# A change to a kernel

A Trainium2 kernel in Tile for eight cores. Each change is traced through the code before it is run; then its result is given, and at the end why.

## The inputs

From the reference program:

~~~python
kernel_name = 'mk_seq_preln_d1_jaxref_r4_848234'
_drawn_inputs = setup_float32
def setup_float32(seed: int=0):
    np.random.seed(seed)
    _w = jnp.asarray
    def _L0_attn_setup():
        import jax, jax.numpy as jnp
        import numpy as np
        N_EMBD = 256
        N_HEAD = 16
        HEAD_DIM = N_EMBD // N_HEAD
        LATENT_DIM = N_EMBD // 2
        B, T = (4, 512)
        key = jax.random.key(0)
        ks = jax.random.split(key, 5)
        def init(k, fan_in, fan_out):
            bound = 1.0 / np.sqrt(fan_in)
            return jax.random.uniform(k, (fan_in, fan_out), jnp.float32, -bound, bound)
        return {'x': jax.random.normal(ks[0], (B, T, N_EMBD), jnp.float32), 'Wc_down': init(ks[1], N_EMBD, LATENT_DIM), 'Wq_up': init(ks[2], LATENT_DIM, N_EMBD), 'Wkv_up': init(ks[3], LATENT_DIM, 2 * HEAD_DIM), 'Wc_proj': init(ks[4], N_EMBD, N_EMBD)}
    _L0_attn_in = _L0_attn_setup()
    def _L0_ffn_setup():
        import jax, jax.numpy as jnp
        import numpy as np
        B, S, N_EMBD = (4, 1024, 256)
        HIDDEN = 4 * N_EMBD
        M_BITS_FC = 3
        M_BITS_PROJ = 3
        BLOCK_K = 32
        def block_quant(v, m_bits, bk):
            *lead, K = v.shape
            vb = v.reshape(*lead, K // bk, bk)
            amax = jnp.max(jnp.abs(vb), axis=-1, keepdims=True)
            tiny = jnp.asarray(2.0 ** (-126), v.dtype)
            e = jnp.floor(jnp.log2(jnp.maximum(amax, tiny)))
            scale = jnp.exp2(e - m_bits)
            q = jnp.round(vb / scale) * scale
            q = vb + jax.lax.stop_gradient(q - vb)
            return q.reshape(v.shape)
        def lowprec_linear(x, w, b, m_bits, bk):
            xq = block_quant(x, m_bits, bk)
            wq = block_quant(w, m_bits, bk)
            return jnp.einsum('bsk,nk->bsn', xq, wq) + b
        key = jax.random.key(0)
        k0, k1, k2 = jax.random.split(key, 3)
        x = jax.random.normal(k0, (B, S, N_EMBD), jnp.float32)
        w_fc = jax.random.normal(k1, (HIDDEN, N_EMBD), jnp.float32) * (1.0 / np.sqrt(N_EMBD))
        b_fc = jnp.zeros((HIDDEN,), jnp.float32)
        w_proj = jax.random.normal(k2, (N_EMBD, HIDDEN), jnp.float32) * (1.0 / np.sqrt(HIDDEN))
        b_proj = jnp.zeros((N_EMBD,), jnp.float32)
        return {'x': x, 'w_fc': w_fc, 'b_fc': b_fc, 'w_proj': w_proj, 'b_proj': b_proj}
    _L0_ffn_in = _L0_ffn_setup()
    _d = {'L0_attn_x': _L0_attn_in['x'], 'L0_attn_Wc_down': _L0_attn_in['Wc_down'], 'L0_attn_Wq_up': _L0_attn_in['Wq_up'], 'L0_attn_Wkv_up': _L0_attn_in['Wkv_up'], 'L0_attn_Wc_proj': _L0_attn_in['Wc_proj'], 'L0_ffn_w_fc': _L0_ffn_in['w_fc'], 'L0_ffn_b_fc': _L0_ffn_in['b_fc'], 'L0_ffn_w_proj': _L0_ffn_in['w_proj'], 'L0_ffn_b_proj': _L0_ffn_in['b_proj']}
    _x0 = _d['L0_attn_x']
    _d['L0_attn_x'] = jax.random.normal(jax.random.fold_in(jax.random.key(0), 1), (8, 1024, 256), dtype=_x0.dtype)
    del _x0
    return _d
def setup_float32(seed=0):
    import zlib
    import numpy as np
    out = dict(_drawn_inputs(seed))
    spreads = {'L0_ffn_b_fc': (0.0, 0.1), 'L0_ffn_b_proj': (0.0, 0.1)}
    factors = {}
    for name, (base, spread) in spreads.items():
        noise = np.random.default_rng([zlib.crc32(name.encode()), seed]).standard_normal(out[name].shape)
        drawn = base * np.exp(spread * noise) if base else spread * noise
        out[name] = jnp.asarray(drawn.astype(out[name].dtype))
    for name, factor in factors.items():
        out[name] = (out[name] * factor).astype(out[name].dtype)
    return out
def setup_inputs():
    return {k: jnp.asarray(v).astype(jnp.bfloat16) for k, v in setup_float32(0).items()}
~~~

## The kernel

This version passes the check below.

~~~python
from concourse import mybir
from concourse.masks import make_identity
F32 = mybir.dt.float32
BF = mybir.dt.bfloat16
I32 = mybir.dt.int32
ACT = mybir.ActivationFunctionType
ALU = mybir.AluOpType
AX = mybir.AxisListType
T = 1024
C = 256
NT = 8
H = 16
HID = 1024
def input_shard_spec():
    return {"L0_attn_x": (("core_a", "core_b", "hbm"), None, None)}
def kernel(tc, ins, outs):
    nc = tc.nc
    V, S, G, PE = nc.vector, nc.scalar, nc.gpsimd, nc.tensor
    x = ins["L0_attn_x"][0]
    wc, wq, wkv, wp = (ins["L0_attn_" + n] for n in ("Wc_down", "Wq_up", "Wkv_up", "Wc_proj"))
    wfc, bfc, wpr, bpr = (ins["L0_ffn_" + n] for n in ("w_fc", "b_fc", "w_proj", "b_proj"))
    out = outs[0]
    with (
        tc.sbuf_pool(name="const", bufs=1) as cst,
        tc.sbuf_pool(name="work", bufs=2) as wk,
        tc.sbuf_pool(name="prob", bufs=6) as pp,
        tc.psum_pool(name="big", bufs=2) as psb,
        tc.psum_pool(name="avp", bufs=1) as psa,
        tc.psum_pool(name="misc", bufs=3) as psm,
    ):
        x_sb = cst.tile([128, NT, C], BF, name="x_sb")
        xr = x.rearrange("(i p) c -> p i c", p=128)
        nc.sync.dma_start(out=x_sb[:, 0:1], in_=xr[:, 0:1])
        wc_sb = cst.tile([128, 2, 128], BF, name="wc_sb")
        nc.scalar.dma_start(out=wc_sb[:], in_=wc[:, :].rearrange("(k p) l -> p k l", p=128))
        wq_sb = cst.tile([128, 256], BF, name="wq_sb")
        nc.scalar.dma_start(out=wq_sb[:], in_=wq[:, :])
        wkv_sb = cst.tile([128, 32], BF, name="wkv_sb")
        nc.sync.dma_start(out=wkv_sb[:], in_=wkv[:, :])
        nc.sync.dma_start(out=x_sb[:, 1:4], in_=xr[:, 1:4])
        nc.sync.dma_start(out=x_sb[:, 4:8], in_=xr[:, 4:8])
        wp_sb = cst.tile([128, 2, 256], BF, name="wp_sb")
        nc.scalar.dma_start(out=wp_sb[:], in_=wp[:, :].rearrange("(k p) c -> p k c", p=128))
        wfc_sb = cst.tile([128, 8, 256], BF, name="wfc_sb")
        nc.sync.dma_start(out=wfc_sb[:], in_=wfc[:, :].rearrange("(n p) k -> p n k", p=128))
        wpr_sb = cst.tile([128, 2, 1024], BF, name="wpr_sb")
        nc.sync.dma_start(out=wpr_sb[:], in_=wpr[:, :].rearrange("(n p) k -> p n k", p=128))
        bfc_sb = cst.tile([1, HID], BF, name="bfc_sb")
        nc.scalar.dma_start(out=bfc_sb[:], in_=bfc[:].unsqueeze(0))
        bpr_sb = cst.tile([128, C], BF, name="bpr_sb")
        nc.scalar.dma_start(out=bpr_sb[:], in_=bpr[:].unsqueeze(0).to_broadcast([128, C]))
        idn = cst.tile([128, 128], BF, name="idn")
        make_identity(nc, idn[:])
        nidn = cst.tile([128, 128], BF, name="nidn")
        V.tensor_scalar(nidn[:], idn[:], -1.0, None, op0=ALU.mult)
        ones = cst.tile([1, 128], BF, name="ones")
        V.memset(ones[:], 1.0)
        sel = cst.tile([1, 4, 32], BF, name="sel")
        V.memset(sel[:], 0.0)
        V.memset(sel[:, :, 16:17], 1.0)
        wq_pad = cst.tile([128, 16, 32], BF, name="wq_pad")
        V.memset(wq_pad[:], 0.0)
        V.tensor_copy(wq_pad[:, :, 0:16], wq_sb[:].rearrange("p (h d) -> p h d", d=16))
        wk_pad = cst.tile([128, 4, 32], BF, name="wk_pad")
        V.memset(wk_pad[:], 0.0)
        V.tensor_copy(wk_pad[:, :, 0:16], wkv_sb[:, 0:16].unsqueeze(1).to_broadcast([128, 4, 16]))
        qT = cst.tile([128, NT, 4, 128], BF, name="qT")
        kT = cst.tile([128, NT, 128], BF, name="kT")
        v_ext = cst.tile([128, NT, 17], BF, name="v_ext")
        V.memset(v_ext[:, :, 16:17], 1.0)
        latT = cst.tile([128, NT, 128], BF, name="latT")
        obuf = cst.tile([128, NT, C], BF, name="obuf")
        every = cst.tile([128, 8, NT, C], BF, name="every")
        def rstd_of(mv, n, tag):
            v = wk.tile([128, n], F32, name=f"v{tag}")
            V.tensor_scalar(v[:], mv[:, :, 1], 1e-5, None, op0=ALU.add)
            sh = wk.tile([128, n], I32, name=f"sh{tag}")
            V.tensor_scalar(sh[:], v[:].bitcast(I32), 1, None, op0=ALU.logical_shift_right)
            y0 = wk.tile([128, n], I32, name=f"y0{tag}")
            V.tensor_scalar(y0[:], sh[:], -1.0, float(0x5F3759DF), op0=ALU.mult, op1=ALU.add)
            w = y0[:].bitcast(F32)
            for it, c in enumerate((3.0, 12.0, 768.0)):
                t = wk.tile([128, n], F32, name=f"t{it}{tag}")
                V.tensor_tensor(out=t[:], in0=w, in1=w, op=ALU.mult)
                V.tensor_tensor(out=t[:], in0=t[:], in1=v[:], op=ALU.mult)
                w2 = wk.tile([128, n], F32, name=f"w{it}{tag}")
                V.scalar_tensor_tensor(out=w2[:], in0=t[:], scalar=c, in1=w, op0=ALU.subtract, op1=ALU.mult)
                w = w2[:]
            r = wk.tile([128, n], F32, name=f"r{tag}")
            V.tensor_scalar(r[:], w, -1.0 / 8192.0, None, op0=ALU.mult)
            return r
        def magic(am, n, tag):
            e = wk.tile([128, n], I32, name=f"e{tag}")
            V.tensor_scalar(e[:], am.bitcast(I32), 0x7F800000, None, op0=ALU.bitwise_and)
            cm = wk.tile([128, n], BF, name=f"cm{tag}")
            V.tensor_scalar(cm[:], e[:].bitcast(F32), 2.0 ** -126, 24.0, op0=ALU.max, op1=ALU.mult)
            return cm
        def quantT(ps, z, cm, b0, nb):
            for b in range(nb):
                o = ps[:, b * 128:(b + 1) * 128]
                PE.matmul(o, lhsT=z[:, (b0 + b) * 128:(b0 + b + 1) * 128], rhs=idn[:], start=True, stop=False, skip_group_check=True)
                for q in range(4):
                    PE.matmul(o[32 * q:32 * q + 32, :], lhsT=cm[:, 4 * (b0 + b) + q:4 * (b0 + b) + q + 1].to_broadcast([128, 32]),
                              rhs=nidn[:], start=False, stop=True, skip_group_check=True, tile_position=(0, 32 * q))
        def qkv(i):
            st = wk.tile([128, 6], F32, name="st1")
            V.bn_stats(out=st[:], in_=x_sb[:, i])
            mv = wk.tile([128, 1, 2], F32, name="mv1")
            V.bn_aggr(out=mv[:, 0], in_=st[:])
            r = rstd_of(mv, 1, "l1")
            xn = wk.tile([128, C], BF, name="xn")
            V.tensor_scalar(xn[:], x_sb[:, i], mv[:, 0, 0:1], r[:], op0=ALU.subtract, op1=ALU.mult)
            tp = psm.tile([128, 2, 128], BF, name="tp", tag="m")
            for k in range(2):
                PE.transpose(tp[:, k], xn[:, k * 128:(k + 1) * 128], idn[:])
            xnT = wk.tile([128, 2, 128], BF, name="xnT")
            V.tensor_copy(xnT[:], tp[:])
            lp = psm.tile([128, 128], F32, name="lp", tag="m")
            for k in range(2):
                PE.matmul(lp[:], lhsT=wc_sb[:, k], rhs=xnT[:, k], start=(k == 0), stop=(k == 1))
            V.tensor_copy(latT[:, i], lp[:])
            kp = psm.tile([128, 256], F32, name="kp", tag="m")
            PE.matmul(kp[:, 0:128], lhsT=wk_pad[:].rearrange("p g d -> p (g d)"), rhs=latT[:, i], start=True, stop=False)
            PE.matmul(kp[:, 0:128], lhsT=sel[:].rearrange("p g d -> p (g d)"), rhs=ones[:], start=False, stop=True)
            V.tensor_copy(kT[:, i], kp[:, 0:128])
            vp = psm.tile([128, 16], F32, name="vp", tag="m")
            PE.matmul(vp[:], lhsT=latT[:, i], rhs=wkv_sb[:, 16:32], start=True, stop=True)
            V.tensor_copy(v_ext[:, i, 0:16], vp[:])
            qp = psm.tile([128, 4, 128], F32, name="qp", tag="m")
            for a in range(4):
                PE.matmul(qp[:, a], lhsT=wq_pad[:, 4 * a:4 * a + 4].rearrange("p g d -> p (g d)"), rhs=latT[:, i], start=True, stop=True)
            V.tensor_copy(qT[:, i], qp[:])
        w1T = cst.tile([128, 2, HID], BF, name="w1T")
        w2T = cst.tile([128, 8, C], BF, name="w2T")
        def quant_weights():
            for (w, nr, nk, dst) in ((wfc_sb, 8, 256, w1T), (wpr_sb, 2, 1024, w2T)):
                nb = nk // 32
                for r in range(nr):
                    am = wk.tile([128, nb], F32, name=f"wam{nk}")
                    V.tensor_reduce(am[:], w[:, r].rearrange("p (b k) -> p b k", k=32), axis=AX.X, op=ALU.max, apply_absolute_value=True)
                    cm = magic(am[:], nb, f"w{nk}")
                    z = wk.tile([128, nk], BF, name=f"wz{nk}")
                    G.tensor_tensor(out=z[:].rearrange("p (b k) -> p b k", k=32), in0=w[:, r].rearrange("p (b k) -> p b k", k=32),
                                    in1=cm[:].unsqueeze(2).to_broadcast([128, nb, 32]), op=ALU.add)
                    for b0 in range(0, nk // 128, 4):
                        nbk = min(4, nk // 128)
                        ps = psm.tile([128, nbk * 128], F32, name="wps", tag="m")
                        quantT(ps[:], z[:], cm, b0, nbk)
                        V.tensor_copy(dst[:, b0:b0 + nbk, r * 128:(r + 1) * 128], ps[:].rearrange("p (b n) -> p b n", n=128))
        def attn(i):
            av = psa.tile([128, H, 17], F32, name="av")
            first = True
            js = [i] + list(range(i))
            for j in js:
                for half in range(2):
                    sp = psb.tile([128, 2, 512], F32, name="sp", tag="b")
                    for gb in range(2):
                        g = 2 * half + gb
                        PE.matmul(sp[:, gb], lhsT=kT[32 * g:32 * g + 17, j], rhs=qT[32 * g:32 * g + 17, i], start=True, stop=True,
                                  tile_position=(32 * g, 0))
                    p = pp.tile([128, 2, 4, 128], BF, name="p")
                    S.activation(p[:].rearrange("p g a t -> p (g a t)"), sp[:].rearrange("p g n -> p (g n)"), ACT.Exp, scale=0.25)
                    if j == i:
                        pf = p[:].rearrange("p g a t -> p (g a) t")
                        G.affine_select(out=pf, in_=pf, pattern=[[0, 8], [1, 128]], compare_op=ALU.is_ge, fill=0.0, base=0, channel_multiplier=-1)
                    for gb in range(2):
                        for a in range(4):
                            h = 4 * a + 2 * half + gb
                            PE.matmul(av[:, h], lhsT=p[:, gb, a], rhs=v_ext[:, j], start=first, stop=(j == js[-1]), skip_group_check=True)
                            first = False
            return av
        def mid(i, av):
            rc = wk.tile([128, H], F32, name="rc")
            V.reciprocal(rc[:], av[:, :, 16])
            y = wk.tile([128, H, 16], BF, name="y")
            V.tensor_tensor(out=y[:], in0=av[:, :, 0:16], in1=rc[:].unsqueeze(2).to_broadcast([128, H, 16]), op=ALU.mult)
            yf = y[:].rearrange("p h d -> p (h d)")
            tp = psm.tile([128, 2, 128], BF, name="tpy", tag="m")
            for k in range(2):
                PE.transpose(tp[:, k], yf[:, k * 128:(k + 1) * 128], idn[:])
            yT = wk.tile([128, 2, 128], BF, name="yT")
            V.tensor_copy(yT[:], tp[:])
            op = psm.tile([128, C], F32, name="op", tag="m")
            for k in range(2):
                PE.matmul(op[:], lhsT=yT[:, k], rhs=wp_sb[:, k], start=(k == 0), stop=(k == 1))
            x1 = wk.tile([128, C], F32, name="x1", bufs=8)
            V.tensor_tensor(out=x1[:], in0=op[:], in1=x_sb[:, i], op=ALU.add)
            st = wk.tile([128, 6], F32, name="st2")
            V.bn_stats(out=st[:], in_=x1[:])
            mv = wk.tile([128, 1, 2], F32, name="mv2")
            V.bn_aggr(out=mv[:, 0], in_=st[:])
            r = rstd_of(mv, 1, "l2")
            xc = wk.tile([128, C], F32, name="xc")
            V.tensor_scalar(xc[:], x1[:], mv[:, 0, 0:1], r[:], op0=ALU.subtract, op1=ALU.mult)
            am = wk.tile([128, 8], F32, name="am1")
            V.tensor_reduce(am[:], xc[:].rearrange("p (b k) -> p b k", k=32), axis=AX.X, op=ALU.max, apply_absolute_value=True)
            cm = magic(am[:], 8, "x")
            z = wk.tile([128, C], BF, name="zx")
            G.tensor_tensor(out=z[:].rearrange("p (b k) -> p b k", k=32), in0=xc[:].rearrange("p (b k) -> p b k", k=32),
                            in1=cm[:].unsqueeze(2).to_broadcast([128, 8, 32]), op=ALU.add)
            ps = psm.tile([128, 256], F32, name="xqp", tag="m")
            quantT(ps[:], z[:], cm, 0, 2)
            xqT = wk.tile([128, 2, 128], BF, name="xqT", bufs=8)
            V.tensor_copy(xqT[:], ps[:].rearrange("p (k t) -> p k t", k=2))
            x1b = wk.tile([128, C], F32, name="x1b", bufs=8)
            G.tensor_tensor(out=x1b[:], in0=x1[:], in1=bpr_sb[:], op=ALU.add)
            return x1b, xqT
        def ffn(i, x1b, xqT):
            hp = psb.tile([128, 2, 512], F32, name="hp", tag="b")
            for nh in range(2):
                PE.matmul(hp[:, nh], lhsT=ones[:], rhs=bfc_sb[:, nh * 512:(nh + 1) * 512], start=True, stop=False)
                for k in range(2):
                    PE.matmul(hp[:, nh], lhsT=xqT[:, k], rhs=w1T[:, k, nh * 512:(nh + 1) * 512], start=False, stop=(k == 1))
            hs = wk.tile([128, HID], F32, name="hs", bufs=3)
            S.activation(hs[:], hp[:].rearrange("p a n -> p (a n)"), ACT.Gelu)
            am = wk.tile([128, 32], F32, name="am2")
            hb = hs[:].rearrange("p (b k) -> p b k", k=32)
            V.tensor_reduce(am[:], hb, axis=AX.X, op=ALU.max, apply_absolute_value=True)
            cm = magic(am[:], 32, "h")
            z = wk.tile([128, HID], BF, name="zh")
            G.tensor_tensor(out=z[:].rearrange("p (b k) -> p b k", k=32), in0=hb, in1=cm[:].unsqueeze(2).to_broadcast([128, 32, 32]), op=ALU.add)
            hqT = wk.tile([128, 8, 128], BF, name="hqT")
            for b0 in (0, 4):
                ps = psm.tile([128, 512], F32, name="hqp", tag="m")
                quantT(ps[:], z[:], cm, b0, 4)
                V.tensor_copy(hqT[:, b0:b0 + 4], ps[:].rearrange("p (k t) -> p k t", k=4))
            fp = psm.tile([128, C], F32, name="fp", tag="m")
            for n in range(8):
                PE.matmul(fp[:], lhsT=hqT[:, n], rhs=w2T[:, n], start=(n == 0), stop=(n == 7))
            V.tensor_tensor(out=obuf[:, i], in0=fp[:], in1=x1b[:], op=ALU.add)
        qkv(0)
        avs = {}
        pend = []
        for i in range(NT):
            av = attn(i)
            if i + 1 < NT:
                qkv(i + 1)
            if i == 0:
                quant_weights()
            pend.append((i, *mid(i, av)))
            if i in (3, 6, 7):
                for args in pend:
                    ffn(*args)
                pend = []
        with tc.collective(replica_groups=[list(range(8))], shared_outs=[every[:]], sems=1) as cc:
            (recv,) = cc.sems
            cc.remote_dma_broadcast_einops(every[:].rearrange("p r i c -> p r (i c)"), obuf[:].rearrange("p i c -> p (i c)"), remote_sem=recv, repeat="R p f -> S p R f")
            cc.wait_inc(recv, 16, acquire=[every[:]])
        nc.sync.dma_start(out=out[:, :, :].rearrange("r (i p) c -> p r i c", p=128), in_=every[:])
~~~

## The check

Each version is built for the chip and then run in the instruction-level simulator with its race detector on. The run must end, and the outputs must be finite and agree with the reference within bounds. A version can fail by a data race, a semaphore race, a deadlock, NaN or inf, wrong values, a read of memory that it has not written, or a refusal by the build. The simulator fills memory that was never written with NaN and refuses most reads of bytes that still belong to an earlier tile. Tile gives a tile its slot at its first write; tiles of one tag take their slots in the order in which the code first writes them, while other ready work may be reordered; a deadlock over slots is found when the kernel is built.

## Change 1, to the kernel above

~~~diff
--- before.py
+++ after.py
@@ -51,8 +51,8 @@
         nc.scalar.dma_start(out=bpr_sb[:], in_=bpr[:].unsqueeze(0).to_broadcast([128, C]))
         idn = cst.tile([128, 128], BF, name="idn")
         make_identity(nc, idn[:])
-        nidn = cst.tile([128, 128], BF, name="nidn")
-        V.tensor_scalar(nidn[:], idn[:], -1.0, None, op0=ALU.mult)
+        prm = cst.tile([128, 32, 4], BF, name="prm")
+        V.tensor_copy(prm[:], idn[:].rearrange("p (b k) -> p k b", b=4))
         ones = cst.tile([1, 128], BF, name="ones")
         V.memset(ones[:], 1.0)
         sel = cst.tile([1, 4, 32], BF, name="sel")
@@ -95,96 +95,111 @@
             cm = wk.tile([128, n], BF, name=f"cm{tag}")
             V.tensor_scalar(cm[:], e[:].bitcast(F32), 2.0 ** -126, 24.0, op0=ALU.max, op1=ALU.mult)
             return cm
-        def quantT(ps, z, cm, b0, nb):
-            for b in range(nb):
-                o = ps[:, b * 128:(b + 1) * 128]
-                PE.matmul(o, lhsT=z[:, (b0 + b) * 128:(b0 + b + 1) * 128], rhs=idn[:], start=True, stop=False, skip_group_check=True)
-                for q in range(4):
-                    PE.matmul(o[32 * q:32 * q + 32, :], lhsT=cm[:, 4 * (b0 + b) + q:4 * (b0 + b) + q + 1].to_broadcast([128, 32]),
-                              rhs=nidn[:], start=False, stop=True, skip_group_check=True, tile_position=(0, 32 * q))
-        def qkv(i):
+        def q_z(eng, z, v, cm, nh):
+            eng.tensor_tensor(out=z.rearrange("p (h k b) -> p h k b", k=32, b=4), in0=v.rearrange("p (h b k) -> p h k b", b=4, k=32),
+                              in1=cm.rearrange("p (h b) -> p h b", b=4).unsqueeze(2).to_broadcast([128, nh, 32, 4]), op=ALU.add)
+        def q_sub(eng, z, cm, nh):
+            zv = z.rearrange("p (h k b) -> p h k b", k=32, b=4)
+            eng.tensor_tensor(out=zv, in0=zv, in1=cm.rearrange("p (h b) -> p h b", b=4).unsqueeze(2).to_broadcast([128, nh, 32, 4]), op=ALU.subtract)
+        def ln1(i):
             st = wk.tile([128, 6], F32, name="st1")
             V.bn_stats(out=st[:], in_=x_sb[:, i])
             mv = wk.tile([128, 1, 2], F32, name="mv1")
             V.bn_aggr(out=mv[:, 0], in_=st[:])
             r = rstd_of(mv, 1, "l1")
-            xn = wk.tile([128, C], BF, name="xn")
+            xn = wk.tile([128, C], BF, name="xn", bufs=4)
             V.tensor_scalar(xn[:], x_sb[:, i], mv[:, 0, 0:1], r[:], op0=ALU.subtract, op1=ALU.mult)
+            return xn
+        def qkv(i, lat, cp):
+            xn = ln1(i)
+            yield 3 * lat
             tp = psm.tile([128, 2, 128], BF, name="tp", tag="m")
             for k in range(2):
                 PE.transpose(tp[:, k], xn[:, k * 128:(k + 1) * 128], idn[:])
             xnT = wk.tile([128, 2, 128], BF, name="xnT")
             V.tensor_copy(xnT[:], tp[:])
+            yield lat
             lp = psm.tile([128, 128], F32, name="lp", tag="m")
             for k in range(2):
                 PE.matmul(lp[:], lhsT=wc_sb[:, k], rhs=xnT[:, k], start=(k == 0), stop=(k == 1))
             V.tensor_copy(latT[:, i], lp[:])
-            kp = psm.tile([128, 256], F32, name="kp", tag="m")
-            PE.matmul(kp[:, 0:128], lhsT=wk_pad[:].rearrange("p g d -> p (g d)"), rhs=latT[:, i], start=True, stop=False)
-            PE.matmul(kp[:, 0:128], lhsT=sel[:].rearrange("p g d -> p (g d)"), rhs=ones[:], start=False, stop=True)
-            V.tensor_copy(kT[:, i], kp[:, 0:128])
-            vp = psm.tile([128, 16], F32, name="vp", tag="m")
-            PE.matmul(vp[:], lhsT=latT[:, i], rhs=wkv_sb[:, 16:32], start=True, stop=True)
-            V.tensor_copy(v_ext[:, i, 0:16], vp[:])
+            yield lat
+            kp = psm.tile([128, 512], F32, name="kp", tag="m")
+            PE.matmul(kp[:, 0:128], lhsT=wk_pad[:].rearrange("p g d -> p (g d)"), rhs=latT[:, i], start=True, stop=False, skip_group_check=True)
+            PE.matmul(kp[:, 0:128], lhsT=sel[:].rearrange("p g d -> p (g d)"), rhs=ones[:], start=False, stop=True, skip_group_check=True)
+            PE.matmul(kp[:, 128:144], lhsT=latT[:, i], rhs=wkv_sb[:, 16:32], start=False, stop=True, skip_group_check=True)
             qp = psm.tile([128, 4, 128], F32, name="qp", tag="m")
             for a in range(4):
                 PE.matmul(qp[:, a], lhsT=wq_pad[:, 4 * a:4 * a + 4].rearrange("p g d -> p (g d)"), rhs=latT[:, i], start=True, stop=True)
-            V.tensor_copy(qT[:, i], qp[:])
+            cp(kT[:, i], kp[:, 0:128])
+            V.tensor_copy(v_ext[:, i, 0:16], kp[:, 128:144])
+            cp(qT[:, i], qp[:])
         w1T = cst.tile([128, 2, HID], BF, name="w1T")
         w2T = cst.tile([128, 8, C], BF, name="w2T")
+        bfc_p = cst.tile([1, 8, 32, 4], BF, name="bfc_p")
         def quant_weights():
-            for (w, nr, nk, dst) in ((wfc_sb, 8, 256, w1T), (wpr_sb, 2, 1024, w2T)):
-                nb = nk // 32
-                for r in range(nr):
-                    am = wk.tile([128, nb], F32, name=f"wam{nk}")
-                    V.tensor_reduce(am[:], w[:, r].rearrange("p (b k) -> p b k", k=32), axis=AX.X, op=ALU.max, apply_absolute_value=True)
-                    cm = magic(am[:], nb, f"w{nk}")
-                    z = wk.tile([128, nk], BF, name=f"wz{nk}")
-                    G.tensor_tensor(out=z[:].rearrange("p (b k) -> p b k", k=32), in0=w[:, r].rearrange("p (b k) -> p b k", k=32),
-                                    in1=cm[:].unsqueeze(2).to_broadcast([128, nb, 32]), op=ALU.add)
-                    for b0 in range(0, nk // 128, 4):
-                        nbk = min(4, nk // 128)
-                        ps = psm.tile([128, nbk * 128], F32, name="wps", tag="m")
-                        quantT(ps[:], z[:], cm, b0, nbk)
-                        V.tensor_copy(dst[:, b0:b0 + nbk, r * 128:(r + 1) * 128], ps[:].rearrange("p (b n) -> p b n", n=128))
-        def attn(i):
-            av = psa.tile([128, H, 17], F32, name="av")
-            first = True
-            js = [i] + list(range(i))
-            for j in js:
-                for half in range(2):
-                    sp = psb.tile([128, 2, 512], F32, name="sp", tag="b")
-                    for gb in range(2):
-                        g = 2 * half + gb
-                        PE.matmul(sp[:, gb], lhsT=kT[32 * g:32 * g + 17, j], rhs=qT[32 * g:32 * g + 17, i], start=True, stop=True,
-                                  tile_position=(32 * g, 0))
-                    p = pp.tile([128, 2, 4, 128], BF, name="p")
-                    S.activation(p[:].rearrange("p g a t -> p (g a t)"), sp[:].rearrange("p g n -> p (g n)"), ACT.Exp, scale=0.25)
-                    if j == i:
-                        pf = p[:].rearrange("p g a t -> p (g a) t")
-                        G.affine_select(out=pf, in_=pf, pattern=[[0, 8], [1, 128]], compare_op=ALU.is_ge, fill=0.0, base=0, channel_multiplier=-1)
-                    for gb in range(2):
-                        for a in range(4):
-                            h = 4 * a + 2 * half + gb
-                            PE.matmul(av[:, h], lhsT=p[:, gb, a], rhs=v_ext[:, j], start=first, stop=(j == js[-1]), skip_group_check=True)
-                            first = False
-            return av
+            G.tensor_copy(bfc_p[:], bfc_sb[:].rearrange("p (h b k) -> p h k b", b=4, k=32))
+            w1f = wfc_sb[:].rearrange("p n k -> p (n k)")
+            w2f = wpr_sb[:].rearrange("p n k -> p (n k)")
+            for part in range(4):
+                w = (w1f if part < 2 else w2f)[:, (part % 2) * 1024:(part % 2 + 1) * 1024]
+                am = wk.tile([128, 32], F32, name="wam")
+                V.tensor_reduce(am[:], w.rearrange("p (b k) -> p b k", k=32), axis=AX.X, op=ALU.max, apply_absolute_value=True)
+                cm = magic(am[:], 32, "w")
+                z = wk.tile([128, 1024], BF, name="wz")
+                q_z(G, z[:], w, cm[:], 8)
+                yield 3
+                q_sub(V, z[:], cm[:], 8)
+                yield 2
+                ps = psm.tile([128, 8, 128], BF, name="wps", tag="m")
+                if part < 2:
+                    for r in range(4):
+                        for k in range(2):
+                            PE.transpose(ps[:, r * 2 + k], z[:, r * 256 + k * 128:r * 256 + (k + 1) * 128], prm[:].rearrange("p k b -> p (k b)"))
+                    V.tensor_copy(w1T[:, :, part * 512:(part + 1) * 512].rearrange("p k (r n) -> p r k n", n=128), ps[:].rearrange("p (r k) n -> p r k n", k=2))
+                else:
+                    for r in range(8):
+                        PE.transpose(ps[:, r], z[:, r * 128:(r + 1) * 128], idn[:])
+                    V.tensor_copy(w2T[:, :, (part - 2) * 128:(part - 1) * 128], ps[:])
+                yield 1
+        def scores(ch):
+            i, j, half = ch
+            sp = psb.tile([128, 2, 512], F32, name="sp", tag="b")
+            for gb in range(2):
+                g = 2 * half + gb
+                PE.matmul(sp[:, gb], lhsT=kT[32 * g:32 * g + 17, j], rhs=qT[32 * g:32 * g + 17, i], start=True, stop=True,
+                          tile_position=(32 * g, 0))
+            return sp
+        def expo(ch, sp):
+            i, j, half = ch
+            p = pp.tile([128, 2, 4, 128], BF, name="p")
+            S.activation(p[:].rearrange("p g a t -> p (g a t)"), sp[:].rearrange("p g n -> p (g n)"), ACT.Exp, scale=0.25)
+            if j == i:
+                pf = p[:].rearrange("p g a t -> p (g a) t")
+                G.affine_select(out=pf, in_=pf, pattern=[[0, 8], [1, 128]], compare_op=ALU.is_ge, fill=0.0, base=0, channel_multiplier=-1)
+            return p
+        x1bs, xqTs = {}, {}
         def mid(i, av):
             rc = wk.tile([128, H], F32, name="rc")
             V.reciprocal(rc[:], av[:, :, 16])
             y = wk.tile([128, H, 16], BF, name="y")
             V.tensor_tensor(out=y[:], in0=av[:, :, 0:16], in1=rc[:].unsqueeze(2).to_broadcast([128, H, 16]), op=ALU.mult)
             yf = y[:].rearrange("p h d -> p (h d)")
+            yield 1
             tp = psm.tile([128, 2, 128], BF, name="tpy", tag="m")
             for k in range(2):
                 PE.transpose(tp[:, k], yf[:, k * 128:(k + 1) * 128], idn[:])
             yT = wk.tile([128, 2, 128], BF, name="yT")
             V.tensor_copy(yT[:], tp[:])
+            yield 1
             op = psm.tile([128, C], F32, name="op", tag="m")
             for k in range(2):
                 PE.matmul(op[:], lhsT=yT[:, k], rhs=wp_sb[:, k], start=(k == 0), stop=(k == 1))
-            x1 = wk.tile([128, C], F32, name="x1", bufs=8)
+            x1 = wk.tile([128, C], F32, name="x1")
             V.tensor_tensor(out=x1[:], in0=op[:], in1=x_sb[:, i], op=ALU.add)
+            x1b = wk.tile([128, C], F32, name="x1b", bufs=8)
+            G.tensor_tensor(out=x1b[:], in0=x1[:], in1=bpr_sb[:], op=ALU.add)
+            x1bs[i] = x1b
             st = wk.tile([128, 6], F32, name="st2")
             V.bn_stats(out=st[:], in_=x1[:])
             mv = wk.tile([128, 1, 2], F32, name="mv2")
@@ -196,54 +211,119 @@
             V.tensor_reduce(am[:], xc[:].rearrange("p (b k) -> p b k", k=32), axis=AX.X, op=ALU.max, apply_absolute_value=True)
             cm = magic(am[:], 8, "x")
             z = wk.tile([128, C], BF, name="zx")
-            G.tensor_tensor(out=z[:].rearrange("p (b k) -> p b k", k=32), in0=xc[:].rearrange("p (b k) -> p b k", k=32),
-                            in1=cm[:].unsqueeze(2).to_broadcast([128, 8, 32]), op=ALU.add)
-            ps = psm.tile([128, 256], F32, name="xqp", tag="m")
-            quantT(ps[:], z[:], cm, 0, 2)
+            q_z(G, z[:], xc[:], cm[:], 2)
+            q_sub(V, z[:], cm[:], 2)
+            yield 7
+            ps = psm.tile([128, 2, 128], BF, name="xqp", tag="m")
+            for k in range(2):
+                PE.transpose(ps[:, k], z[:, k * 128:(k + 1) * 128], idn[:])
             xqT = wk.tile([128, 2, 128], BF, name="xqT", bufs=8)
-            V.tensor_copy(xqT[:], ps[:].rearrange("p (k t) -> p k t", k=2))
-            x1b = wk.tile([128, C], F32, name="x1b", bufs=8)
-            G.tensor_tensor(out=x1b[:], in0=x1[:], in1=bpr_sb[:], op=ALU.add)
-            return x1b, xqT
-        def ffn(i, x1b, xqT):
+            V.tensor_copy(xqT[:], ps[:])
+            xqTs[i] = xqT
+        def ffn1(i):
             hp = psb.tile([128, 2, 512], F32, name="hp", tag="b")
+            bf = bfc_p[:].rearrange("p h k b -> p (h k b)")
             for nh in range(2):
-                PE.matmul(hp[:, nh], lhsT=ones[:], rhs=bfc_sb[:, nh * 512:(nh + 1) * 512], start=True, stop=False)
+                PE.matmul(hp[:, nh], lhsT=ones[:], rhs=bf[:, nh * 512:(nh + 1) * 512], start=True, stop=False)
                 for k in range(2):
-                    PE.matmul(hp[:, nh], lhsT=xqT[:, k], rhs=w1T[:, k, nh * 512:(nh + 1) * 512], start=False, stop=(k == 1))
+                    PE.matmul(hp[:, nh], lhsT=xqTs[i][:, k], rhs=w1T[:, k, nh * 512:(nh + 1) * 512], start=False, stop=(k == 1))
+            return hp
+        def gelu(i, hp):
             hs = wk.tile([128, HID], F32, name="hs", bufs=3)
             S.activation(hs[:], hp[:].rearrange("p a n -> p (a n)"), ACT.Gelu)
+            return hs
+        def ffn2(i, hs):
+            hv = hs[:].rearrange("p (h k b) -> p h b k", k=32, b=4)
             am = wk.tile([128, 32], F32, name="am2")
-            hb = hs[:].rearrange("p (b k) -> p b k", k=32)
-            V.tensor_reduce(am[:], hb, axis=AX.X, op=ALU.max, apply_absolute_value=True)
+            V.tensor_reduce(am[:].rearrange("p (h b) -> p h b", b=4), hv, axis=AX.X, op=ALU.max, apply_absolute_value=True)
             cm = magic(am[:], 32, "h")
             z = wk.tile([128, HID], BF, name="zh")
-            G.tensor_tensor(out=z[:].rearrange("p (b k) -> p b k", k=32), in0=hb, in1=cm[:].unsqueeze(2).to_broadcast([128, 32, 32]), op=ALU.add)
+            cb = cm[:].rearrange("p (h b) -> p h b", b=4).unsqueeze(2).to_broadcast([128, 8, 32, 4])
+            zv = z[:].rearrange("p (h k b) -> p h k b", k=32, b=4)
+            G.tensor_tensor(out=zv, in0=hs[:].rearrange("p (h k b) -> p h k b", k=32, b=4), in1=cb, op=ALU.add)
+            V.tensor_tensor(out=zv, in0=zv, in1=cb, op=ALU.subtract)
+            yield 6
+            ps = psm.tile([128, 8, 128], BF, name="hqp", tag="m")
+            for b in range(8):
+                PE.transpose(ps[:, b], z[:, b * 128:(b + 1) * 128], idn[:])
             hqT = wk.tile([128, 8, 128], BF, name="hqT")
-            for b0 in (0, 4):
-                ps = psm.tile([128, 512], F32, name="hqp", tag="m")
-                quantT(ps[:], z[:], cm, b0, 4)
-                V.tensor_copy(hqT[:, b0:b0 + 4], ps[:].rearrange("p (k t) -> p k t", k=4))
+            V.tensor_copy(hqT[:], ps[:])
+            yield 2
             fp = psm.tile([128, C], F32, name="fp", tag="m")
             for n in range(8):
                 PE.matmul(fp[:], lhsT=hqT[:, n], rhs=w2T[:, n], start=(n == 0), stop=(n == 7))
-            V.tensor_tensor(out=obuf[:, i], in0=fp[:], in1=x1b[:], op=ALU.add)
-        qkv(0)
-        avs = {}
-        pend = []
+            V.tensor_tensor(out=obuf[:, i], in0=fp[:], in1=x1bs[i][:], op=ALU.add)
+            cc.remote_dma_broadcast_einops(every[:, :, i], obuf[:, i], remote_sem=cc.sems[i], repeat="R p f -> S p R f")
+            cc.wait_inc(cc.sems[i], 16, acquire=[every[:, :, i]])
+            nc.sync.dma_start(out=out[:, i * 128:(i + 1) * 128, :].rearrange("r p c -> p r c"), in_=every[:, :, i])
+        chunks = []
         for i in range(NT):
-            av = attn(i)
-            if i + 1 < NT:
-                qkv(i + 1)
-            if i == 0:
-                quant_weights()
-            pend.append((i, *mid(i, av)))
-            if i in (3, 6, 7):
-                for args in pend:
-                    ffn(*args)
-                pend = []
-        with tc.collective(replica_groups=[list(range(8))], shared_outs=[every[:]], sems=1) as cc:
-            (recv,) = cc.sems
-            cc.remote_dma_broadcast_einops(every[:].rearrange("p r i c -> p r (i c)"), obuf[:].rearrange("p i c -> p (i c)"), remote_sem=recv, repeat="R p f -> S p R f")
-            cc.wait_inc(recv, 16, acquire=[every[:]])
-        nc.sync.dma_start(out=out[:, :, :].rearrange("r (i p) c -> p r i c", p=128), in_=every[:])
+            ex = [("e", i, j, h) for j in [i] + list(range(i)) for h in range(2)]
+            if i == 6:
+                ex = ex[:8] + [("g", k) for k in range(5)] + ex[8:]
+            chunks += ex
+        chunks += [("g", 5), ("g", 6), ("g", 7)]
+        with (
+            tc.collective(replica_groups=[list(range(8))], shared_outs=[every[:]], sems=8) as cc,
+            tc.manual_schedule(engines={mybir.EngineType.PE, mybir.EngineType.Activation}),
+        ):
+            def drain(g):
+                for _ in g:
+                    pass
+            drain(qkv(0, 1, S.copy))
+            drain(qkv(1, 1, S.copy))
+            bg = []
+            for i in range(2, NT):
+                bg.append([max(0, i * (i + 1) - 10), qkv(i, 1, V.tensor_copy)])
+            bg.append([4, quant_weights()])
+            psums, avs, pend = {}, {}, {}
+            def emit_pe(n):
+                ch = chunks[n]
+                psums[n] = scores(ch[1:]) if ch[0] == "e" else ffn1(ch[1])
+            def emit_av(ch, p):
+                i, j, half = ch
+                if (j, half) == (i, 0):
+                    avs[i] = psa.tile([128, H, 17], F32, name="av")
+                av = avs[i]
+                last = (j, half) == ((i - 1 if i else 0), 1)
+                for gb in range(2):
+                    for a in range(4):
+                        h = 4 * a + 2 * half + gb
+                        PE.matmul(av[:, h], lhsT=p[:, gb, a], rhs=v_ext[:, j], start=((j, half, gb, a) == (i, 0, 0, 0)), stop=last, skip_group_check=True)
+                if last:
+                    bg.append([t + 1, mid(i, av)])
+            LA = 2
+            t = 0
+            avq = []
+            need = {}
+            def run_bg():
+                for e in list(bg):
+                    if e[0] <= t:
+                        try:
+                            e[0] = t + next(e[1])
+                        except StopIteration:
+                            bg.remove(e)
+            for n in range(LA):
+                emit_pe(n)
+            n = 0
+            while n < len(chunks) or bg or avq:
+                if n < len(chunks):
+                    ch = chunks[n]
+                    if ch[0] == "e":
+                        p = expo(ch[1:], psums.pop(n))
+                        avq.append((t + (2 if ch[1] == ch[2] else 0), ch[1:], p))
+                    else:
+                        bg.append([t, ffn2(ch[1], gelu(ch[1], psums.pop(n)))])
+                    if n + LA < len(chunks):
+                        nx = chunks[n + LA]
+                        while nx[0] == "g" and nx[1] not in xqTs:
+                            while avq:
+                                emit_av(*avq.pop(0)[1:])
+                            t += 1
+                            run_bg()
+                        emit_pe(n + LA)
+                    n += 1
+                while avq and avq[0][0] <= t:
+                    emit_av(*avq.pop(0)[1:])
+                run_bg()
+                t += 1
~~~

### Trace

1. Hunks in order.
 - `nidn` goes, `prm` [128,32,4] arrives: a column-permuted identity.
 - `quantT` goes; `q_z` and `q_sub` do add-magic and subtract-magic elementwise, writing z in (h k b) order.
 - `ln1` is split out of `qkv`, which becomes a generator; `kp` grows to 512 fp32 and also holds v; `xn` has bufs=4; the kT and qT copies go through `cp`.
 - `quant_weights` is a generator of four parts; `bfc_p` is new; tags `wam`, `wz`, `wps`.
 - `attn` is split into `scores`, `expo`, `emit_av`; `mid` and `ffn2` are generators; `x1` drops to two buffers.
 - One broadcast, wait and output DMA per row tile, with `sems=8`.
 - A chunk scheduler runs under `manual_schedule` for PE and Activation.

2. Permutation consistency. z position h·128+k·4+b holds channel h·128+b·32+k. `prm[p,k,b] = idn[p, b*32+k]`, so prm column k·4+b has its one at row b·32+k. For w1 (part<2), z holds w_fc[n, permuted c]; the transpose is out[m,n'] = sum over p of z[p,m]·prm[p,n']. Partition m is then permuted c, and column n' = 4k+b takes row n = 32b+k. Hidden is therefore permuted in (h k b) order within each 128, and c on partitions is permuted as in `xqT`, whose z came from `q_z` too. Contraction matches. `bfc_p` is permuted to (h k b) in the same way, so the bias matches hidden order.

3. Hidden in `ffn2`: hs is in (h k b) order; `hv` views it as h b k for block maxima, so `am` index 4h+b is the true block. `zv` in place adds `cb`[h,k,b], consistent. `hqT[:, b]` partitions are 4k+b. For w2, w_proj[n, hidden] passes `q_z`, giving z in (h k b) order; the transpose with `idn` gives partition 4k+b, columns n. `w2T[:, :, (part-2)*128:(part-1)*128]` gives columns 0:128 then 128:256. Match.

4. Weight slices: `w1f` is [128, 2048], part 0 columns 0:1024, so n tiles 0..3; z[:, r*256+k*128] is tile r, half k. `dst` columns part·512 + r·128: right. `w2f` part 2 is n tile 0. `am` of 32 blocks of 32, `q_z` nh=8: 8·128=1024. Right.

5. Is the BF z exact? cm = 24·2^e is 1.5·2^(e+4); bf16 has eight significant bits, so between 16·2^e and 32·2^e the spacing is 2^(e-3), the quantum wanted. |v|<2·2^e keeps the sum in 22..26. The difference is at most 16 quanta, exact in bf16. The old code did the subtraction on the PE; the same number results. The fp32 internal add rounds once before bf16 for fp32 input, as before.

6. Operands. `q_z` on G reads SBUF only; `q_sub` on V, SBUF only. Broadcast cm over [128,nh,32,4] is a 4-dim pattern: partition plus three free dims. In `q_z`, v as p h k b with steps 128,1,32 is three free dims, within a 4-D layout. `tensor_reduce` with hv [128,8,4,32] over X, output [128,8,4]: shapes agree. `ps[:].rearrange("p (r k) n -> p r k n")` to a destination `p r k n` of w1T: steps n-tile 128, k 1024, unit; three free dims. Fine.

7. Transpose output dtype BF in PSUM: `ps` [128,8,128] BF is 2048 B, exactly one bank. The Trainium skill's PSUM page says transposes write the input dtype, two-byte elements pair into aligned words at unit step, and each clears the bank's bits without touching other data. Eight per bank with no accumulation is sound. `prm` rhs is rearranged to [128,128] contiguous.

8. `kp` bank: first matmul start=True on columns 0:128 clears the bits of the 2 KiB bank; second accumulates; the v matmul at columns 128:144 with start=False finds its bits clear, so it overwrites. All three outputs cover 128 partitions. The tile is 512 fp32, a whole bank, so no neighbour shares it. Does `sel` add to v? It writes 0:128 only. Closed.

9. `av` [128,16,17] fp32 = 1088 B in one bank; start only at (i,0,0,0), half 0, gb 0, a 0, whose h is 0. The first chunk for i is j=i, half=0, since `ex` begins with i. Others find bits clear and overwrite. `last`: js = [i,0..i-1], so the last j is i-1, or 0 when i=0. Right. PSUM banks: psb 2×2 banks, psa 1, psm 3: eight.

10. Order of avq. Diagonal entries wait t+2; the queue is FIFO and later entries sit behind. For i=0: two chunks at t=0,1. At t=0 (0,0,0) is queued for t=2; at t=1 the second for t=3; at t=2 the chunk (1,1,0) is queued for 4. `emit_av` of the last i=0 entry at t=3 adds mid(0) at t=4, and `run_bg` at t=4 runs it. The first av of i=1 is emitted at t=4 before `run_bg`: in t=4's loop body, `while avq` emits (1,1,0) due at 4, PE first, writing a new `av` in the bufs=1 slot. mid(0)'s reads of the old av (`V.reciprocal`) are emitted only afterwards, in `run_bg`.

11. Is that a deadlock? PE is manually ordered: av(1)'s first matmul needs slot psa, released when av(0)'s accessors finish. av(0)'s remaining accessors are the V ops in mid(0)'s first segment, emitted later in program order but on V, which carry no dependency on av(1). Releases depend on all accessors; V is not in the manual engines, so its reads may go as soon as av(0) is complete. They depend on the PE's last av(0) matmul, already ahead of av(1) in PE order, plus `rc` and `y` slots. The only cycle would be V waiting for a PE instruction after av(1). `rc` and `y` have two buffers with tile users earlier in time. So the PE waits and V frees it: no cycle here.

12. Same check for later i. `emit_av` last at time t queues mid at t+1; the next diagonal's entry is due at its own +2. For i=1 to 2: chunk (1,0,1) is n=5, (2,2,0) n=6, due 8. Entry (1,0,1) is due 5, emitted at 5; mid at 6, and run at t=6. av(2) comes at t=8, after mid(1)'s first segment. Good for non-diagonal tails.

13. xn/qkv readiness. bg entry i starts at max(0, i(i+1)-10): i=2 at 0, 3 at 2, 4 at 10, 5 at 20, 6 at 32, 7 at 46. Chunks before i number i(i+1); scores for i are emitted at n = i(i+1)-2. i=2: n=6, emitted at t=4. qkv(2,1) yields 3,1,1: t=0 ln1, t=3 transposes, t=4 latent, t=5 kT/qT. scores (2,2,0) are emitted inside iteration n=4, t=4, before `run_bg` at t=4 and t=5. So kT[:,2] and qT[:,2] are read before any write.14. Re-count of that. The `for n in range(LA)` prologue issues chunks 0 and 1 with no `run_bg`. Iteration n=0 has t=0 and issues chunk 2; n=4 has t=4 and issues chunk 6, since `t += 1` comes once per iteration and no "g" chunk arrives this early. Chunks 0-1 are i=0, 2-5 are i=1, 6 is ("e",2,2,0). `e[0] = t + next(e[1])`: 0→3→4→5. The last segment, with `cp(kT[:, i], ...)` and `cp(qT[:, i], ...)`, is traced at t=5. Chunk 7 is also issued at t=5, inside the `if n < len(chunks)` part and before `run_bg`. Both chunks read kT[:,2] and qT[:,2] early. `kT` and `qT` have no memset.

15. Could reordering save it? Tile draws dependencies from the order in which accesses are traced, so the later copy becomes a write after the read, and PE is manually scheduled besides. Other i: i=3 last segment at t=2+5=7, scores at t=10; i=4 at 15, scores 18; i=7 start 46, done 51, while scores come at 56-2+5 inserted "g" chunks or later. Only i=2 misses.

16. Remaining places. The weights start at 4 and use 6 steps per part, 24 steps, ready by about 28, ahead of the first "g" at n=50. For the broadcasts, each row tile has its own `cc.sems[i]`, counted to 16 once, on disjoint `every[:, :, i]`, so no increment is shared. `xn` with four buffers and `x1` with two have short lives. No other failure was traced.

17. Forecast: the scores matmuls of row tile 2 read kT[:,2] and qT[:,2], bytes of live tiles that nothing has written, on every schedule. NaN would then spread through Exp into the outputs, but the unwritten read comes first.

Verdict before the run: it reads memory that it has not written, or goes out of bounds (chance of passing: 4 in 100).

### Result

The version read memory that it had not written, or went out of bounds.

~~~text
concourse.bass_interp.WorkerFailure: Worker process crashed during simulation: 1 (exit code 1), 2 (exit code 1), 3 (exit code 1), 4 (exit code 1), 5 (exit code 1), 6 (exit code 1), 7 (exit code 1), 8 (exit code 1)
Worker 1 raised RuntimeError: Attempt to read data for sbuf tensor kT_151 (id: 22) accessed memory that's uninitialized
(The other workers' errors are in this exception's `raised`, and on stderr.)
~~~

## Trying a fix

Step 14 found this: kT in worker 1's line is the tile whose slice kT[:, 2] chunk 6 reads at t=4, while qkv(2) writes it at t=5. Row tile 2 has to finish before the loop, so it joins the two drained calls.

~~~diff
--- before.py
+++ after.py
@@ -273,6 +273,7 @@
             drain(qkv(0, 1, S.copy))
             drain(qkv(1, 1, S.copy))
+            drain(qkv(2, 1, V.tensor_copy))
             bg = []
-            for i in range(2, NT):
+            for i in range(3, NT):
                 bg.append([max(0, i * (i + 1) - 10), qkv(i, 1, V.tensor_copy)])
             bg.append([4, quant_weights()])
~~~

The drained call traces kT[:, 2] and qT[:, 2] before chunk 0. Row tiles 3 to 7 finish at t=7, 15, 25, 37 and 51, before their first scores at 10, 18, 28, 40 and at least 59. The risks left are what the crash hid: the permuting transpose through prm, and the eight broadcasts. None shows a fault on paper. Chance of passing: 77 in 100.

The patched version passed the check.

The run confirms that tracing row tile 2's projections before the loop is enough for the check; the patched version was not run on a chip. This cures the fault. It gives up interleaving `qkv(2)` with the first chunks: on the manually ordered PE its matmuls now precede chunk 0. Row tile 2 need not finish before the loop, as the try says: its last segment only has to be traced before chunk 6 is issued at t=4. Since the wake is already 0, shorter yields are another place: with `lat` 0 the last segment falls at t=3, untested.

## Why change 1 failed

The rule comes from the code and Tile's tracing: a read depends only on writes traced before it. In the passing kernel `qkv(i + 1)` stood wholly before the next `attn`.

A chip would be harmed (not run): nothing writes those bytes before the matmul, so the diagonal scores of row tile 2 (chunks 6 and 7) come from stale SBUF.

The trace in hindsight. The forecast was right, for the right cause. Steps 13 and 14 decided it. Step 15's "Only i=2 misses" holds too: the patched version changed row tile 2 alone and passed.

At least two details were wrong. In step 1 `wps` is a tile name under tag "m", not a tag of its own. In step 3 the add is not in place, since it reads `hs` and writes `zv`; only the subtraction is in place.

A deadlock over slots is found when the kernel is built, and the failing version reached the simulator, so steps 10–12 were right that no slot cycle was there; the patched version keeps that `av` and `mid` order. The permutation, rounding and PSUM steps are likewise supported by its pass in the simulator.

To carry over. When straight-line producer calls become generators woken by a step counter, tabulate for each slice that is read the step that traces its write and the step that emits its first read, prologue lookahead and order within the iteration included, the smallest indices first.
